# A change to a kernel

A Trainium2 kernel in raw Bass. Each change is traced through the code before it is run; then its result is given, and at the end why.

## The inputs

From the reference program:

~~~python
kernel_name = 'mk_gps_d2_gnn_r16_f355c3'
~~~

The reference program's inputs, by name, type and shape:

~~~text
x: float32 [625, 768]
src: int32 [10000]
dst: int32 [10000]
edge_type_3: int32 [10000]
node_type_3: int32 [625]
L0_gnn_node_emb: float32 [3, 128]
L0_gnn_w_rel1: float32 [3, 896, 896]
L0_gnn_w_root1: float32 [896, 896]
L0_gnn_b1: float32 [896]
L0_gnn_w_rel2: float32 [3, 896, 768]
L0_gnn_w_root2: float32 [896, 768]
L0_gnn_b2: float32 [768]
L0_gnn_w_rel3: float32 [3, 768, 768]
L0_gnn_w_root3: float32 [768, 768]
L0_gnn_b3: float32 [768]
L0_mix_W_qkv: float32 [768, 2304]
L0_mix_b_qkv: float32 [2304]
L0_mix_W_proj: float32 [768, 768]
L0_mix_b_proj: float32 [768]
L0_mix_random_features: float32 [256, 64]
L0_ffn_w_fc: float32 [192, 768]
L0_ffn_b_fc: float32 [192]
L0_ffn_w_proj: float32 [768, 192]
L0_ffn_b_proj: float32 [768]
L0_ffn_alpha_e: float32 [3]
L0_ffn_alpha_r: float32 [3]
L1_gnn_W: float32 [768, 768]
L1_gnn_b: float32 [768]
L1_mix_W_qkv: float32 [768, 2304]
L1_mix_W_proj: float32 [768, 768]
L1_mix_b_proj: float32 [768]
L1_mix_gamma: float32 [768]
L1_mix_beta: float32 [768]
L1_mix_random_features: float32 [256, 64]
L1_ffn_Wg_s: float32 [1, 768, 1536]
L1_ffn_Wu_s: float32 [1, 768, 1536]
L1_ffn_Wd_s: float32 [1, 1536, 768]
L1_ffn_Wg_r: float32 [8, 768, 1536]
L1_ffn_Wu_r: float32 [8, 768, 1536]
L1_ffn_Wd_r: float32 [8, 1536, 768]
L1_ffn_W_router: float32 [768, 8]
L1_ffn_expert_bias: float32 [8]
~~~

## The kernel

This version passes the check below. Parts that the changes do not touch are left out, as marked.

~~~python
from contextlib import ExitStack
import numpy as np
import concourse.bass as bass
from concourse import mybir
F32 = mybir.dt.float32
F32R = mybir.dt.float32r
BF16 = mybir.dt.bfloat16
F16 = mybir.dt.float16
I32 = mybir.dt.int32
U32 = mybir.dt.uint32
ALU = mybir.AluOpType
ACT = mybir.ActivationFunctionType
AX = mybir.AxisListType
P = 128
NODES = 625
TT = (NODES + P - 1) // P
TS = [min(P, NODES - P * t) for t in range(TT)]
ROWS = [(t, 0, P) for t in range(TT - 1)] + [(TT - 1, 0, 112), (TT - 1, 112, TS[TT - 1])]
HN = 314
NT = 2 * HN
D = 768
KD = D // P
EMB = 128
D1 = D + EMB
K1 = D1 // P
EDGES = 10000
EP = 125
ET = EDGES // EP
RELS = 3
# ... lines 30 to 35 left out
HP = 96
# ... lines 37 to 40 left out
RING_SLOTS = 2
def weight_view(w):
    return w.rearrange("(k p) n -> p k n", p=P)
class Ring:
    def __init__(self, k):
        self.raw = k.sb("ring_raw", [P, RING_SLOTS, WE_GNN], F32)
        self.hi = k.sb("ring_hi", [P, RING_SLOTS, WE_GNN], F32R)
        self.lo = k.sb("ring_lo", [P, RING_SLOTS, WE_GNN], F32R)
        self.loaded = [k.lasting_sem(f"ring_loaded{i}") for i in range(RING_SLOTS)]
# ... lines 50 to 52 left out
    def landed(self, g):
        return 16 * sum(self.parts[g % RING_SLOTS:g + 1:RING_SLOTS])
class Stream:
    def __init__(self, ring, chunks):
        self.ring, self.chunks, self.base = ring, chunks, len(ring.parts)
        ring.parts += [len(parts) for _, _, parts in chunks]
        self.freed = {}
        self.next = None
    def split(self, n):
        return self.ring.lo_done, self.base + n + 1
    def views(self, n):
        kt, cols, _ = self.chunks[n]
        slot = (self.base + n) % RING_SLOTS
        return [b[:, slot, 0:kt * cols].rearrange("p (k c) -> p k c", c=cols) for b in (self.ring.hi, self.ring.lo)]
def load_chunk(sp, st, n):
    g, ring = st.base + n, st.ring
    kt, cols, parts = st.chunks[n]
    if g >= RING_SLOTS:
        sp.wait_ge(ring.lo_done, g - RING_SLOTS + 1)
    dst = ring.raw[:, g % RING_SLOTS, 0:kt * cols].rearrange("p (k c) -> p k c", c=cols)
    for c0, c1, src in parts:
        sp.dma_start(dst[:, :, c0:c1], src).then_inc(ring.loaded[g % RING_SLOTS], 16)
def preload(sp, st):
    for n in range(RING_SLOTS):
        load_chunk(sp, st, n)
def stream_loads(sp, st):
    for n in range(RING_SLOTS, len(st.chunks)):
        load_chunk(sp, st, n)
    if st.next:
        preload(sp, st.next)
def ring_high(act, st, n):
    if n == len(st.chunks):
        act.wait_ge(*st.freed[n - RING_SLOTS])
        return ring_high(act, st.next, 0)
    if n >= RING_SLOTS:
        act.wait_ge(*st.freed[n - RING_SLOTS])
    g, ring = st.base + n, st.ring
    size = st.chunks[n][0] * st.chunks[n][1]
    act.wait_ge(ring.loaded[g % RING_SLOTS], ring.landed(g))
    act.activation(ring.hi[:, g % RING_SLOTS, 0:size], ring.raw[:, g % RING_SLOTS, 0:size], ACT.Copy).then_inc(ring.hi_done, 1)
def ring_low(dve, st, n):
    if n == len(st.chunks):
        return ring_low(dve, st.next, 0)
    g, ring = st.base + n, st.ring
    size = st.chunks[n][0] * st.chunks[n][1]
    raw, hi, lo = [b[:, g % RING_SLOTS, 0:size] for b in (ring.raw, ring.hi, ring.lo)]
# ... lines 99 to 105 left out
def attend_chunks(w_qkv):
    pw = weight_view(w_qkv)
    chunks = {}
    for c, n in enumerate(V_CHUNK):
        chunks[n] = (KD, 256, [(0, 256, pw[:, :, 2 * D + c * 256:2 * D + (c + 1) * 256])])
    for p, n in enumerate(PAIR_CHUNK):
        chunks[n] = (KD, 256, [(0, P, pw[:, :, p * P:(p + 1) * P]), (P, 2 * P, pw[:, :, D + p * P:D + (p + 1) * P])])
    return [chunks[n] for n in range(len(chunks))]
def square_chunks(w):
    return [one_chunk(w, 256, c * 256) for c in range(D // 256)]
def column_cuts(d_out):
    return [(c, min(256, d_out - c)) for c in range(0, d_out, 256)]
def rgcn_chunks(w_rel, w_root):
    d_in, d_out = w_root.shape
    sides, chunks = (w_rel[0], w_rel[1], w_rel[2], w_root), []
    for c, w in column_cuts(d_out):
        for group in (sides[0:2], sides[2:4]) if w == P else [(m,) for m in sides]:
            chunks.append((d_in // P, w * len(group),
                           [(w * i, w * (i + 1), weight_view(m)[:, :, c:c + w]) for i, m in enumerate(group)]))
    return chunks
def split_product(pe, out, lhs, rhs, first, last):
    for i, (a, b) in enumerate(((0, 0), (0, 1), (1, 0))):
        mm = pe.matmul(out, lhs[a], rhs[b], start=(first and i == 0), stop=(last and i == 2))
    return mm
def split_product_wide(pe, bank_pair, lhs, rhs, first, last):
    for i, (a, b) in enumerate(((0, 0), (0, 1), (1, 0))):
        for h in range(2):
            mm = pe.matmul(bank_pair[:, h, 0:HN], lhs[a], rhs(b, h),
                           start=(first and i == 0), stop=(last and i == 2))
# ... lines 135 to 167 left out
def phase_attend(k, name, second, rf=None):
    FUNC = ACT.Exp if second else ACT.Relu
    KV_SCALE = 1.0 / MF if second else 1.0 / (DH * MF)
    with ExitStack() as ctx:
        k.begin(ctx)
        st = k.streams[name]
# ... lines 174 to 222 left out
        def _(sp):
# ... lines 224 to 226 left out
            stream_loads(sp, st)
# ... lines 228 to 244 left out
        def _(pe):
            def values(c):
                pe.wait_ge(*st.split(V_CHUNK[c]))
                wh = st.views(V_CHUNK[c])
                for t in range(TT):
# ... lines 250 to 252 left out
                    for j in range(KD):
                        mm = split_product(pe, k.banks[i % 2][0:TS[t], 0:256],
# ... lines 255 to 257 left out
            def project_unit(p, u):
# ... lines 259 to 262 left out
                if u == 0:
                    pe.wait_ge(*st.split(n))
# ... lines 265 to 268 left out
                mm = split_product_wide(pe, qk_pair[a], [w[:, j, a * P:(a + 1) * P] for w in st.views(n)],
# ... lines 270 to 365 left out
            for a in range(2):
                mm = pe.transpose(k.banks[7][0:DH, a * P:(a + 1) * P], rfin[:, a, :], k.ident[:])
# ... lines 368 to 380 left out
        def _(act):
# ... lines 382 to 393 left out
            def qk_high(p, a, heads=(0, 1)):
# ... lines 395 to 400 left out
                for hd in heads:
# ... lines 402 to 404 left out
                    else:
                        ins = act.activation(dst, src, ACT.Identity, bias=bq[own(hd), a * PAIRS + p:a * PAIRS + p + 1])
# ... lines 407 to 432 left out
            for p in range(PAIRS):
# ... lines 434 to 484 left out
                if second:
                    if p >= 1:
                        act.wait_ge(s["at_out"], p)
                    for n, hd in enumerate((1, 0)):
                        act.wait_ge(s["at_mm"], 2 * p + n + 1)
                        act.activation(halves(den[own(hd), :]), num_pair(hd)[other(hd), :, 0:HN], ACT.Identity,
                                       bias=tiny[other(hd), 0:1]).then_inc(s["den_f"], 1)
# ... lines 492 to 643 left out
def phase_project(k, name, src, dst, edge_type, node_emb, node_type):
    flat = k.psum[:].rearrange("p b n -> p (b n)")
    with ExitStack() as ctx:
        k.begin(ctx)
        st = k.streams[name]
        at = k.gnn[:, RELS * TT * NT:(RELS * TT + 2 * KD) * NT].rearrange("p (j a n) -> p j a n", j=KD, a=2)
# ... lines 650 to 663 left out
        cuts = np.cumsum([0, RELS * ET, 2 * RELS * ET, ET, RELS * ET, STEPS, SW, NT, NT]).tolist()
# ... lines 665 to 714 left out
        def _(pe):
# ... lines 716 to 725 left out
            for c in range(3):
                pe.wait_ge(*st.split(c))
# ... lines 728 to 754 left out
        def _(act):
            for t in range(KD):
                act.activation(at[:, t, 0, :], at_f[:, t, :], ACT.Copy).then_inc(s["t_hi"], 1)
# ... lines 758 to 781 left out
        def _(dve):
# ... lines 783 to 811 left out
            def type_rows():
                dve.wait_ge(s["own_made"], 1)
                for g in range(1, 4):
                    rows = slice(32 * g, 32 * (g + 1))
                    ins = dve.tensor_scalar(own[rows, :], own[rows, :], -32.0 * g, None, ALU.add)
# ... lines 817 to 857 left out
            for j in range(KD):
                dve.wait_ge(s["t_hi"], j + 1)
                dve.tensor_tensor(at[:, j, 1, :], at_f[:, j, :], at[:, j, 0, :].bitcast(F32), ALU.subtract)\
# ... lines 861 to 899 left out
SW = TT * P
# ... lines 901 to 921 left out
GROUP = 8
# ... lines 923 to 928 left out
def window_pieces(n):
    first, slope = window_line(n // GROUP)
    w0, pieces = first + slope * (n % GROUP), []
# ... lines 932 to 938 left out
def phase_start(k, src, dst, edge_type, b_qkv, b_proj, rf):
    flat = k.psum[:].rearrange("p b n -> p (b n)")
    with ExitStack() as ctx:
# ... lines 942 to 967 left out
        def _(sp):
# ... lines 969 to 972 left out
            load_chunk(sp, k.streams["m0"], 0)
# ... lines 974 to 976 left out
            sp.dma_start(k.out_bias[:], b_proj.partition_broadcast(P)).then_inc(s["small_in"], 16)
            sp.dma_start(k.features_in[:], rf.rearrange("(a p) d -> p a d", p=P)).then_inc(s["small_in"], 16)
            load_chunk(sp, k.streams["m0"], 1)
# ... lines 980 to 983 left out
        def _(pool):
            pool.iota(iota_i[:], [[1, SW]], base=0, channel_multiplier=0).then_inc(s["iota_made"], 1)
            for g in range(ET // GROUP):
                first, slope = window_line(g)
                pool.iota(begin_i[:, g * GROUP:(g + 1) * GROUP], [[slope, GROUP]], base=first, channel_multiplier=0)\
# ... lines 989 to 991 left out
            pool.memset(k.ident[:], 0.0).then_inc(s["consts"], 1)
            pool.wait_ge(s["consts"], 1)
            pool.affine_select(out=k.ident[:], in_=k.ident[:], compare_op=ALU.not_equal, fill=1.0, base=0,
                               pattern=[[-1, P]], channel_multiplier=1).then_inc(s["consts"], 1)
        @block.vector
        def _(dve):
# ... lines 998 to 1003 left out
            def strips(g):
                at = slice(g * GROUP, (g + 1) * GROUP)
                columns = iota[0:EP, 0:WINDOW].rearrange("p (o w) -> p o w", o=1).broadcast_to([EP, GROUP, WINDOW])
                places = within[:, at].rearrange("p (j o) -> p j o", o=1).broadcast_to([EP, GROUP, WINDOW])
                dve.tensor_tensor(dst_hot[:, at, :], columns, places, ALU.is_equal).then_inc(s["strip"], 1)
            def low(i):
                t, j0, j1 = X_TURNS[i]
                dve.wait_ge(s["hi_done"], i + 1)
                at = slice(t * P, t * P + TS[t])
                dve.tensor_tensor(k.xt[:, j0:j1, 1, at], x_turned(j0, j1, TS[t]), k.xt[:, j0:j1, 0, at].bitcast(F32),
# ... lines 1014 to 1059 left out
        def _(act):
            def hot(n):
# ... lines 1062 to 1064 left out
                act.activation(away[:, i % 2, :], iota[0:EP, :], ACT.Abs, bias=minus[:, 0, n:n + 1]).then_inc(s["away"], 1)
                act.wait_ge(s["away"], i + 1)
                act.activation(src_hot[:, n % UNROLL, :], away[:, i % 2, :], ACT.Relu, bias=weight[:, 0, n:n + 1],
# ... lines 1068 to 1091 left out
        def _(pe):
            def turn(i):
# ... lines 1094 to 1099 left out
                for j in range(j0, j1):
                    mm = pe.transpose(k.banks[7][:, (j - j0) * P:(j - j0) * P + TS[t]], xn[0:TS[t], t, j * P:(j + 1) * P],
                                      k.ident[0:TS[t], 0:TS[t]])
# ... lines 1103 to 1108 left out
            for i in range(3):
                mm = pe.transpose(edges_t[:, i, :], edges_r[:, i, :], k.ident[0:ET, 0:ET])
# ... lines 1111 to 1129 left out
STEPS = RELS * ET // RECOUNT
def rgcn_plan(d_out):
    cuts, jobs, chunk_of, y_of, y_jobs = column_cuts(d_out), [], {}, {}, []
    chunks = 0
    for c, (_, w) in enumerate(cuts):
        groups = [(0, 1), (2, 3)] if w == P else [(0,), (1,), (2,), (3,)]
        for group in groups:
            for i, r in enumerate(group):
                chunk_of[c, r] = (chunks, i * w)
            rels = [r for r in group if r < RELS]
            if rels:
                for i, r in enumerate(rels):
                    y_of[c, r] = (len(y_jobs), i * w)
                y_jobs.append((c, rels))
            chunks += 1
        order = (("Y", 0), ("Y", 2), ("G", 0), ("G", 1), ("R", 3), ("G", 2)) if w == P else \
# ... lines 1146 to 1155 stand in the diff
        y = k.sb(f"{name}_y", [P, 2, TT, 2, 256], F32R)
        room = k.a[:].rearrange("p t d -> p (t d)")
        acc = room[:, RELS * NT:(RELS + 2) * NT].rearrange("p (m n) -> p m n", m=2)
        part = room[:, (RELS + 2) * NT:(RELS + 3) * NT]
        b = k.sb(f"{name}_b", [P, mt], F32)
        s = signals(k, name, (
            "small", "chain", "y_mm", "y_hi", "y_lo", "g_mm", "g_read", "h_f", "h_hi", "h_lo",
            "sum_mm", "sum_read", "ew_zero", "ew_mm", "ew_hi", "ew_lo"))
        if layer == 0:
# ... lines 1165 to 1168 left out
        for kind, c, r in jobs:
            if kind != "Y":
                g_at[c, r] = g_count
                g_count += cuts[c][1] // P
        y_read = {}
        for (c, r), (v, _) in y_of.items():
            y_read[v] = max(y_read.get(v, 0), g_at[c, r] + cuts[c][1] // P)
            st.freed[chunk_of[c, r][0]] = (s["y_mm"], TT * (v + 1))
        for c in range(len(cuts)):
            st.freed[chunk_of[c, RELS][0]] = (s["g_mm"], g_at[c, RELS] + cuts[c][1] // P)
        begins, seen = {}, set()
        for job in jobs:
            n = chunk_of[job[1], job[2]][0]
            if job[0] != "G" and n not in seen:
                seen.add(n)
                if layer == 0 and n + 1 < len(st.chunks):
                    begins[job] = n + 1
        ends = {chunk_of[c, r][0]: (kind, c, r) for kind, c, r in jobs if kind != "G"}
        splits = {job: n + RING_SLOTS for n, job in ends.items() if n + RING_SLOTS <= len(st.chunks)}
        block = ctx.enter_context(k.nc.Block())
        def width(c, r):
            return cuts[c][1] * len(y_jobs[y_of[c, r][0]][1])
        @block.sync
        def _(sp):
            sp.dma_start(b[:], bias.rearrange("(m p) -> p m", p=P), allow_slow_non_contiguous=True).then_inc(s["small"], 16)
            stream_loads(sp, st)
        @block.gpsimd
        def _(pool):
            k.clear_last(pool)
            if layer == 0:
# ... lines 1199 to 1206 left out
            if layer == 0:
                pool.wait_ge(k.summed, 16 * RELS)
        @block.tensor
        def _(pe):
# ... lines 1211 to 1218 left out
            def embed_products(n):
                w = st.chunks[n][1]
                pe.wait_ge(*st.split(n))
                if n >= 1:
                    pe.wait_ge(s["ew_lo"], n)
                for a, v in enumerate(st.views(n)):
                    mm = pe.matmul(k.banks[3][0:EMB_ROWS, 0:w], k.emb[:], v[:, KD, :], start=(a == 0), stop=(a == 1))
                mm.then_inc(s["ew_mm"], 1)
            if layer == 0:
# ... lines 1228 to 1230 left out
            for job in jobs:
                kind, c, r = job
                n, off = chunk_of[c, r]
                if kind == "Y":
                    w = width(c, r)
                    pe.wait_ge(*st.split(n))
                    wh = [v[:, :, off:off + w] for v in st.views(n)]
                    for t in range(TT):
# ... lines 1239 to 1245 stand in the diff
                        if layer == 0:
                            pe.wait_ge(s["ew_lo"], n + 1)
                            mm = pe.matmul(k.banks[i % 3][0:TS[t], 0:w], k.kind_rows[0:TYPE_ROWS, t * P:t * P + TS[t]],
                                           ew[0:TYPE_ROWS, n % 2, off:off + w], start=False, stop=True)
                        mm.then_inc(s["y_mm"], 1)
                        if t == EMBED_TILE and job in begins:
                            embed_products(begins[job])
                        if layer == 0 and i == 4:
                            sum_counts(2)
                    continue
                for m in range(cuts[c][1] // P):
# ... lines 1257 to 1260 left out
                    elif layer == 0:
                        pe.wait_ge(s["sum_read"], 2 * RELS)
                    if kind == "G":
                        v, col = y_of[c, r]
                        pe.wait_ge(s["y_lo"], TT * (v + 1))
# ... lines 1266 to 1271 left out
                    else:
                        pe.wait_ge(*st.split(n))
                        cols = slice(off + m * P, off + (m + 1) * P)
                        wh = [v[:, :, cols] for v in st.views(n)]
                        for j in range(full):
                            mm = split_product_wide(pe, pair, [v[:, j, :] for v in wh],
                                                    lambda b_, h: h_in(j)[:, b_, h * HN:(h + 1) * HN], j == 0, j == kt - 1)
                        if layer == 0:
                            pe.wait_ge(s["ew_lo"], n + 1)
                            for h in range(2):
                                mm = pe.matmul(pair[:, h, 0:HN], ew[0:TYPE_ROWS, n % 2, cols],
                                               k.kind_rows[0:TYPE_ROWS, h * HN:(h + 1) * HN], start=False, stop=True)
# ... lines 1284 to 1289 stand in the diff
                w = st.chunks[n][1]
                if n == 0:
                    act.wait_ge(s["ew_zero"], 1)
                if n >= 2:
                    act.wait_ge(*st.freed[n - 2])
                act.wait_ge(s["ew_mm"], n + 1)
                act.activation(ew[0:EMB_ROWS, n % 2, 0:w], k.banks[3][0:EMB_ROWS, 0:w], ACT.Copy).then_inc(s["ew_hi"], 1)
            if layer == 0:
                embed_high(0)
            ring_high(act, st, 1)
            for job in jobs:
# ... lines 1301 to 1315 left out
                if kind == "G" and r == 2:
                    for m in range(cuts[c][1] // P):
                        i = 2 * c + m
                        act.wait_ge(s["h_f"], i + 1)
                        act.activation(h_out(i)[:, 0, :], acc[:, m, :], ACT.Copy).then_inc(s["h_hi"], 1)
        @block.vector
        def _(dve):
            link = Link(dve, s["chain"])
            def inverse(r, h):
# ... lines 1325 to 1331 left out
                link(dve.tensor_tensor(k.inv[:, r, h * HN:(h + 1) * HN], cnt[:], pos[:], ALU.mult))
            def embed_low(n):
                w = st.chunks[n][1]
# ... lines 1335 to 1337 left out
            if layer == 0:
# ... lines 1339 to 1341 left out
            dve.wait_ge(s["small"], 16)
            for job in jobs:
                kind, c, r = job
                if kind == "Y":
                    v, w = y_of[c, r][0], width(c, r)
                    for t in range(TT):
                        i = TT * v + t
                        dve.wait_ge(s["y_hi"], i + 1)
                        dve.tensor_tensor(y[0:TS[t], v % 2, t, 1, 0:w], k.banks[i % 3][0:TS[t], 0:w],
                                          y[0:TS[t], v % 2, t, 0, 0:w].bitcast(F32), ALU.subtract).then_inc(s["y_lo"], 1)
                        if t == EMBED_TILE and job in begins:
                            embed_low(begins[job])
                        if layer == 0 and i in INVERSE_AT:
# ... lines 1355 to 1358 left out
                ms = cuts[c][1] // P
                for m in range(ms):
# ... lines 1361 to 1364 left out
                    if kind == "G" and r == 0:
                        if c > 0:
                            dve.wait_ge(s["h_lo"], 2 * (c - 1) + m + 1)
                        dve.tensor_tensor(halves(sum_), src, halves(k.inv[:, r, :]), ALU.mult).then_inc(s["g_read"], 1)
                        dve.wait_ge(s["g_read"], i + 1)
                    elif kind == "G":
                        dve.tensor_tensor(halves(part), src, halves(k.inv[:, r, :]), ALU.mult).then_inc(s["g_read"], 1)
# ... lines 1372 to 1381 left out
                    if kind == "G" and r == 2:
                        dve.tensor_scalar(sum_, sum_, 0.0, None, ALU.max).then_inc(s["h_f"], 1)
                        if m == ms - 1:
                            for m2 in range(ms):
                                o = 2 * c + m2
                                dve.wait_ge(s["h_hi"], o + 1)
                                dve.tensor_tensor(h_out(o)[:, 1, :], acc[:, m2, :], h_out(o)[:, 0, :].bitcast(F32),
                                                  ALU.subtract).then_inc(s["h_lo"], 1)
def turn_into(pe, k, src, t, banks):
    for j in range(KD):
        mm = pe.transpose(banks[j // 4][:, (j % 4) * P:(j % 4) * P + TS[t]], src[0:TS[t], j * P:(j + 1) * P],
                          k.ident[0:TS[t], 0:TS[t]])
# ... lines 1394 to 1397 left out
        ins = act.activation(k.xt[:, j0:j1, 0, t * P:t * P + TS[t]], src, ACT.Copy)
    return ins
def turned_low(dve, k, t, banks):
    for bank, (j0, j1) in zip(banks, ((0, 4), (4, KD))):
        src = bank[:, 0:(j1 - j0) * P].rearrange("p (j n) -> p j n", n=P)[:, :, 0:TS[t]]
        at = slice(t * P, t * P + TS[t])
        ins = dve.tensor_tensor(k.xt[:, j0:j1, 1, at], src, k.xt[:, j0:j1, 0, at].bitcast(F32), ALU.subtract)
# ... lines 1405 to 1418 left out
GELU_C = float(np.sqrt(2.0 / np.pi))
SPANS = ((0, EMBEDS[0]), (EMBEDS[0], EMBEDS[1]), (EMBEDS[1], EMBEDS[2]))
PREP_AT = 3
PREPS = 7
PARTS = ((0, 3), (3, TT))
# ... lines 1424 to 1430 stand in the diff
    LAST = len(cuts) - 1
    with ExitStack() as ctx:
        k.begin(ctx)
        st = k.streams[name]
        y = k.sb(f"{name}_y", [P, 2, TT, 2, W], F32R)
        acc = k.a[:].rearrange("p t d -> p (t d)")[:, RELS * NT:RELS * NT + TT * W].rearrange("p (t n) -> p t n", n=W)
        b = k.sb(f"{name}_b", [P, D], F32)
        inv_t = k.sb(f"{name}_inv", [P, TT, RELS], F32)
        bn3 = k.sb(f"{name}_bn", [P, TT, len(cuts), 6], F32)
# ... lines 1440 to 1447 left out
        cut = np.cumsum([0, 2 * KD * H_FF, 4 * D, 4 * NT]).tolist()
# ... lines 1449 to 1459 left out
        s = signals(k, name, (
            "small", "chain", "inv_turned", "inv_read", "y_mm", "y_hi", "y_lo", "g_mm", "g_read",
            "ffn_in", "scaled", "w_turned", "w_hi", "w_lo", "row_hi", "edge_set",
            "mv_ready", "root_ready", "shift_made", "xn_ready", "turned", "t_hi", "t_lo",
            "h_mm", "h_f", "g_in", "g_tanh", "h_g", "h_hi", "h_lo", "o_mm", "o_read",
            "mv2_ready", "root2_ready", "shift2_made", "xn2_ready", "turned2", "t2_hi", "t2_lo"))
        jobs = [(kind, c, r) for c in range(len(cuts))
                for kind, r in (("Y", 0), ("Y", 1), ("G", 0), ("Y", 2), ("G", 1), ("R", 3), ("G", 2))]
        body = jobs[:-2]
        y_at = {(c, r): RELS * c + r for c in range(len(cuts)) for r in range(RELS)}
# ... lines 1470 to 1475 left out
        for c in range(len(cuts)):
# ... lines 1477 to 1501 left out
                     half[0:HP, i:i + 1]) for i, c0, c1 in spans]
        @block.sync
        def _(sp):
            sp.dma_start(b[:], bias.partition_broadcast(P)).then_inc(s["small"], 16)
            sp.dma_start(al[:, 0:3], alpha_e.partition_broadcast(P)).then_inc(s["ffn_in"], 16)
            sp.dma_start(al[:, 3:6], alpha_r.partition_broadcast(P)).then_inc(s["ffn_in"], 16)
            sp.dma_start(pr[:], w_proj.rearrange("(k p) h -> p k h", p=P)).then_inc(s["ffn_in"], 16)
            sp.dma_start(bf[:], b_fc.rearrange("(g p) -> p g", p=HP), allow_slow_non_contiguous=True).then_inc(s["ffn_in"], 16)
            sp.wait_ge(s["inv_read"], 1)
            sp.dma_start(bp[HP:HP + 1, :], b_proj.rearrange("(o d) -> o d", o=1)).then_inc(s["ffn_in"], 16)
            sp.dma_start(fc, w_fc.rearrange("(g p) d -> p g d", p=HP)).then_inc(s["ffn_in"], 16)
            stream_loads(sp, st)
        @block.gpsimd
        def _(pool):
            k.clear_last(pool)
        @block.tensor
        def _(pe):
            def turn_weights(n):
                if n == 0:
                    pe.wait_ge(s["ffn_in"], 16 * 6)
                    pe.wait_ge(s["inv_read"], 1)
                else:
                    pe.wait_ge(s["w_lo"], n)
                if n < 3:
                    for jj in range(2):
                        for g in range(2):
                            c0, j = jj * H_FF + g * HP, 2 * n + jj
                            mm = pe.transpose(k.banks[7][:, c0:c0 + HP], fc[:, g, j * P:(j + 1) * P], k.ident[0:HP, 0:HP])
                else:
                    g, side = divmod(n - 3, 2)
                    for i in range(3):
                        mm = pe.transpose(k.banks[7][0:HP, i * P:(i + 1) * P], pr[:, 3 * side + i, g * HP:(g + 1) * HP], k.ident[:])
# ... lines 1534 to 1544 left out
            def root_tile(c, t):
# ... lines 1546 to 1548 left out
                wh = st.views(4 * c + 3)
                for j in range(kt):
                    mm = split_product(pe, g_bank(i)[0:TS[t], 0:W], [h_in(j)[:, a, t * P:t * P + TS[t]] for a in range(2)],
                                       [v[:, j, :] for v in wh], j == 0, j == kt - 1)
                mm.then_inc(s["g_mm"], 1)
            def turn_node(t):
                pe.wait_ge(s["xn_ready"], t + 1)
                if t == 0:
                    pe.wait_ge(s["y_lo"], RELS * len(cuts) * TT)
# ... lines 1558 to 1562 left out
            def hidden(u):
# ... lines 1564 to 1566 left out
                for j in range(KD):
                    mm = split_product(pe, hidden_bank(u)[0:HP, 0:c1 - c0],
# ... lines 1569 to 1571 left out
            def ffn_out(i):
                t, c = divmod(i, 2)
                if i == 0:
                    pe.wait_ge(s["edge_set"], 1)
                    pe.wait_ge(s["h_lo"], 2)
                if i == 6:
                    pe.wait_ge(s["h_lo"], 4)
                if i >= 4:
                    pe.wait_ge(s["o_read"], i - 3)
                for g in range(2):
                    rows = HP + 1 - g
                    mm = split_product(pe, out_bank(i)[0:TS[t], 0:CUT],
                                       [h[0:rows, g, a, t * P:t * P + TS[t]] for a in range(2)],
                                       [w1[0:rows, a, g, c * CUT:(c + 1) * CUT] for a in range(2)], g == 0, g == 1)
                mm.then_inc(s["o_mm"], 1)
            def turn_out(t):
                pe.wait_ge(s["xn2_ready"], t + 1)
# ... lines 1589 to 1599 stand in the diff
                    wh = st.views(4 * c + r)
                    for t in range(TT):
# ... lines 1602 to 1608 stand in the diff
                        mm.then_inc(s["y_mm"], 1)
                elif kind == "G":
                    pe.wait_ge(s["y_lo"], TT * (y_at[c, r] + 1))
                    for t in range(TT):
                        message_tile(c, r, t)
                else:
# ... lines 1615 to 1620 stand in the diff
            for t in range(3):
                root_tile(LAST, t)
            pe.wait_ge(s["y_lo"], TT * (y_at[LAST, 2] + 1))
            for t in range(3):
                message_tile(LAST, 2, t)
# ... lines 1626 to 1642 left out
        def _(act):
# ... lines 1644 to 1650 left out
            def root(n):
                t0, t1 = PARTS[n]
                act.wait_ge(s["mv_ready"], t1)
                act.activation(k.root[:, t0:t1], k.mv[:, t0:t1, 1], ACT.Sqrt, bias=eps[:, 0:1]).then_inc(s["root_ready"], 1)
            def normal(n):
                t0, t1 = PARTS[n]
                act.wait_ge(s["shift_made"], n + 1)
                for t in range(t0, t1):
# ... lines 1659 to 1661 left out
                    act.activation(xn(t)[0:ts, :], k.x[0:ts, t, :], ACT.Identity, bias=k.shift[0:ts, t:t + 1],
# ... lines 1663 to 1666 left out
            def hidden_in(u):
# ... lines 1668 to 1670 left out
                act.activation(sq[u], src, ACT.Square, bias=bf[:, g:g + 1]).then_inc(s["h_f"], 1)
                act.activation(hf[u], src, ACT.Identity, bias=bf[:, g:g + 1]).then_inc(s["h_f"], 1)
# ... lines 1673 to 1680 left out
            def root2(n):
                t0, t1 = PARTS[n]
                act.wait_ge(s["mv2_ready"], t1)
                act.activation(k.root[:, t0:t1], k.mv[:, t0:t1, 1], ACT.Sqrt, bias=eps[:, 0:1]).then_inc(s["root2_ready"], 1)
            def normal2(n):
                t0, t1 = PARTS[n]
                act.wait_ge(s["shift2_made"], n + 1)
                for t in range(t0, t1):
                    ts = TS[t]
                    act.activation(k.a[0:ts, t, :], k.x[0:ts, t, :], ACT.Identity, bias=k.shift[0:ts, t:t + 1],
# ... lines 1691 to 1695 left out
            for n, (kind, c, r) in enumerate(body):
# ... lines 1697 to 1704 left out
                if kind != "G" and 4 * c + r + RING_SLOTS <= len(st.chunks):
                    ring_high(act, st, 4 * c + r + RING_SLOTS)
# ... lines 1707 to 1739 left out
        def _(dve):
# ... lines 1741 to 1774 left out
            def message_sum(c, r, t):
# ... lines 1776 to 1778 left out
                dve.scalar_tensor_tensor(sum_, g_bank(i)[0:ts, 0:W], inv_t[0:ts, t, r:r + 1],
# ... lines 1780 to 1807 left out
            def hidden_low(u):
                c0, c1, g = UNITS_H[u]
                dve.wait_ge(s["h_hi"], u + 1)
                dve.tensor_tensor(h[0:HP, g, 1, c0:c1], hf[u], h[0:HP, g, 0, c0:c1].bitcast(F32), ALU.subtract)\
                    .then_inc(s["h_lo"], 1)
# ... lines 1813 to 1822 left out
                link(ins)
                dve.bn_aggr(k.mv[0:ts, t, :], k.bn[0:ts, t, :, :].rearrange("p h s -> p (h s)")).then_inc(s["mv2_ready"], 1)
            def scale2(n):
                dve.wait_ge(s["mv2_ready"], PARTS[n][1])
                inverse_root(dve, link, k, *PARTS[n], s["root2_ready"], n + 1).then_inc(s["shift2_made"], 1)
# ... lines 1828 to 1840 stand in the diff
                    for t in range(TT):
                        i = TT * v + t
                        dve.wait_ge(s["y_hi"], i + 1)
                        dve.tensor_tensor(y[0:TS[t], v % 2, t, 1, :], y_bank(i)[0:TS[t], 0:W],
                                          y[0:TS[t], v % 2, t, 0, :].bitcast(F32), ALU.subtract).then_inc(s["y_lo"], 1)
# ... lines 1846 to 1848 left out
                else:
                    for t in range(TT):
                        ins = message_sum(c, r, t)
                    if r == 2:
                        link(ins)
                        for t in range(TT):
                            ins = cut_stats(c, t)
# ... lines 1856 to 1861 stand in the diff
                    weights_low(n - PREP_AT)
                if n == PREP_AT + PREPS:
                    edge_rows()
            for t in range(3):
                root_sum(LAST, t)
# ... lines 1867 to 1900 left out
def gnn_block(k, I):
    with ExitStack() as ctx:
# ... lines 1903 to 1909 left out
        k.inv = k.a[:].rearrange("p t d -> p (t d)")[:, 0:RELS * NT].rearrange("p (r n) -> p r n", r=RELS)
        k.total_dram = k.nc.dram_tensor("count_total_dram", (P, TT * NT), F32).ap()
        k.kind_rows = k.sb("types_sb", [P, NT], F32R)
        k.emb = k.sb("emb_sb", [P, EMB_ROWS], F32R)
        phase_project(k, "p0", I["src"], I["dst"], I["edge_type_3"], I["L0_gnn_node_emb"], I["node_type_3"])
        hb = k.gnn[:, RELS * TT * NT:].rearrange("p (j a n) -> p j a n", j=K1, a=2)
# ... lines 1916 to 1924 stand in the diff
def phase_mix_out(k, name, b_proj, gamma, beta, x_src, bias, router, shared):
    UNITS = 3 * TT
    BANKS = 6
    with ExitStack() as ctx:
        k.begin(ctx)
        st = k.streams[name]
        room = k.sb(f"{name}_room", [P, 2 * TT * D], F32R)
        at = room[:, 0:KD * 2 * NT].rearrange("p (j a n) -> p j a n", j=KD, a=2)
# ... lines 1933 to 1937 left out
        rows = k.sb(f"{name}_rows", [P, 4, D], F32)
        bp, gm, bt, bg = [rows[:, i, :] for i in range(4)]
# ... lines 1940 to 1946 left out
        s = signals(k, name, (
            "rows_loaded", "x_loaded", "total_loaded", "chain", "shift_made", "t_hi", "t_lo", "xn_made", "u_mm", "proj_out",
            "looped", "adj_made", "deg_mm", "deg_ready", "deg_root", "dinv_made", "var_ready", "root_ready", "normed",
            "y_hi", "y_lo", "o_mm", "o_read", "router_in", "router_hi", "eps_set", "mv3_ready", "root3_ready", "shift3_made",
# ... lines 1951 to 1960 left out
        def _(sp):
            for t, r0, r1 in ROWS:
                sp.dma_start(k.x[r0:r1, t, :], x_src[t * P + r0:t * P + r1, :]).then_inc(s["x_loaded"], 16)
            for i, row in enumerate((b_proj, gamma, beta, bias)):
                sp.dma_start(rows[:, i, :], row.partition_broadcast(P)).then_inc(s["rows_loaded"], 16)
            load_chunk(sp, st, 2)
# ... lines 1967 to 1970 left out
            for n in range(3, 6):
                load_chunk(sp, st, n)
# ... lines 1973 to 1983 left out
        def _(pe):
            def bank_free(u):
                v = u - BANKS
                if v >= UNITS:
                    pe.wait_ge(s["y_lo"], v - UNITS + 1)
                elif v >= 0:
                    pe.wait_ge(s["proj_out"], v + 1)
            for u in range(2 * UNITS):
                n, t = divmod(u, TT)
                if t == 0:
                    pe.wait_ge(*st.split(n))
                wh = st.views(n)
                bank_free(u)
                src = at if u < UNITS else k.xt
                for j in range(KD):
                    if u == 0:
                        pe.wait_ge(s["t_lo"], j + 1)
                    mm = split_product(pe, unit_bank(u)[0:TS[t], 0:256],
# ... lines 2002 to 2012 left out
            pe.wait_ge(s["y_lo"], UNITS)
# ... lines 2014 to 2029 left out
        def _(act):
            def root(n):
                t0, t1 = PARTS[n]
                act.wait_ge(s["mv3_ready"], t1)
                act.activation(k.root[:, t0:t1], k.mv[:, t0:t1, 1], ACT.Sqrt, bias=eps[:, 0:1]).then_inc(s["root3_ready"], 1)
            def normal(n):
                t0, t1 = PARTS[n]
                act.wait_ge(s["shift3_made"], n + 1)
                for t in range(t0, t1):
                    ts = TS[t]
                    act.activation(y_sb[0:ts, t, :], k.x[0:ts, t, :], ACT.Identity, bias=k.shift[0:ts, t:t + 1],
# ... lines 2041 to 2044 left out
            for j in range(KD):
                act.activation(at[:, j, 0, :], at_f[:, j, :], ACT.Copy).then_inc(s["t_hi"], 1)
# ... lines 2047 to 2049 left out
            for t in range(TT):
                act.activation(y_sb[0:TS[t], t, :], k.x[0:TS[t], t, :], ACT.Identity, bias=shift[0:TS[t], t:t + 1],
# ... lines 2052 to 2062 left out
            for i in range(UNITS):
# ... lines 2064 to 2072 left out
                if ROOT_AT + 1 <= i < ROOT_AT + 1 + TT:
# ... lines 2074 to 2076 left out
                    act.activation(y_sb[0:TS[t], t, :], y_sb[0:TS[t], t, :], ACT.Identity, bias=shift[0:TS[t], t:t + 1],
# ... lines 2078 to 2088 left out
        def _(dve):
# ... lines 2090 to 2114 left out
            def y_low(i):
# ... lines 2116 to 2118 left out
                dve.scalar_tensor_tensor(y[0:TS[t], t, 1, cols], unit_bank(UNITS + i)[0:TS[t], 0:256], dinv[0:TS[t], t:t + 1],
                                         y[0:TS[t], t, 0, cols].bitcast(F32), ALU.mult, ALU.subtract).then_inc(s["y_lo"], 1)
# ... lines 2121 to 2143 left out
            for j in range(KD):
                dve.wait_ge(s["t_hi"], j + 1)
                dve.tensor_tensor(at[:, j, 1, :], at_f[:, j, :], at[:, j, 0, :].bitcast(F32), ALU.subtract)\
# ... lines 2147 to 2154 left out
            for i in range(UNITS):
# ... lines 2156 to 2161 left out
                if i == LOOPS_AT:
                    dve.wait_ge(s["total_loaded"], 16)
                    for t in range(TT):
                        ts = TS[t]
                        ins = dve.tensor_tensor(total[0:ts, t, t * P:t * P + ts], total[0:ts, t, t * P:t * P + ts],
                                                k.ident[0:ts, 0:ts], ALU.add)
# ... lines 2168 to 2229 left out
def phase_router_shared(k, name, wg, wu, wd, routed):
# ... lines 2231 to 2233 left out
    with ExitStack() as ctx:
# ... lines 2235 to 2262 left out
        before = k.sb(f"{name}_before", [P, 2, EXPERTS + 1], F32)
# ... lines 2264 to 2270 left out
        at = k.sb(f"{name}_at", [P, TT, 2], F32)
# ... lines 2272 to 2340 left out
        def _(pe):
            def views(i):
                return [w[:, i % SPL, :].rearrange("p (k c) -> p k c", c=GC) for w in (whi, wlo)]
# ... lines 2344 to 2389 left out
            def down(c):
                pe.wait_ge(s["lo_done"], 5 + c)
                wh = views(4 + c)
                for t in range(TT):
# ... lines 2394 to 2398 left out
                    for f in range(FT):
                        if i == 0:
                            pe.wait_ge(s["h_lo"], f + 1)
# ... lines 2402 to 2443 left out
        def _(act):
# ... lines 2445 to 2447 left out
            act.activation(halves(turned[:]), logit_pair[:, :, 0:HN], ACT.Identity, bias=k.router_b[:, 0:1]).then_inc(s["logits_out"], 1)
# ... lines 2449 to 2476 left out
        def _(dve):
# ... lines 2478 to 2602 left out
            def low(f):
                dve.wait_ge(s["h_hi"], f + 1)
                dve.tensor_tensor(ht[:, f, 1, :], hf[:, f % 2, :], ht[:, f, 0, :].bitcast(F32),
                                  ALU.subtract).then_inc(s["h_lo"], 1)
# ... lines 2607 to 2618 left out
            for f in range(FT):
                pair_ready(dve, f, 1)
                dve.wait_ge(s["silu"], f + 1)
                if f >= 2:
                    dve.wait_ge(s["h_lo"], f - 1)
# ... lines 2624 to 2676 left out
def phase_routed_experts(k, name, routed, shared):
    with ExitStack() as ctx:
# ... lines 2679 to 3006 left out
        def _(pe):
# ... lines 3008 to 3094 left out
            def widen_double(j, i):
# ... lines 3096 to 3107 left out
                for q in range(KD // 2):
                    rows = xs[:, 3 * (part % 2) + q, :, :]
# ... lines 3110 to 3112 left out
            def narrow_double(j, i):
# ... lines 3114 to 3122 left out
                for half in range(2):
                    cols = slice(half * DC, (half + 1) * DC)
                    for q in range(2):
                        rows = hts[:, 2 * n + q, :, :]
# ... lines 3127 to 3165 left out
def phase_shared_last(k, name, wg, wu, wd, out):
    SPL = 3
    CH = 6
    with ExitStack() as ctx:
# ... lines 3170 to 3172 left out
        after, between = RING * CH_ELEMS + SPL * WE_MOE, SPL * WE_MOE
# ... lines 3174 to 3215 left out
        def _(pe):
            def views(i):
                return [w[:, i % SPL, :].rearrange("p (k c) -> p k c", c=GC) for w in (whi, wlo)]
# ... lines 3219 to 3232 left out
            def down():
                for c in range(2):
                    wait_low(pe, 4 + c)
                    wh = views(4 + c)
                    for t in range(TT):
# ... lines 3238 to 3242 left out
                        for f in range(FT):
                            if i == 0:
                                pe.wait_ge(s["h_lo"], f + 1)
# ... lines 3246 to 3286 left out
        def _(dve):
# ... lines 3288 to 3293 left out
            for f in range(FT):
                pair_ready(dve, f, 1)
                dve.wait_ge(s["silu"], f + 1)
                if f >= 2:
                    dve.wait_ge(s["h_lo"], f - 1)
# ... lines 3299 to 3301 left out
                dve.tensor_tensor(ht[f][:, 1, :], hf[:, f % 2, :], ht[f][:, 0, :].bitcast(F32),
                                  ALU.subtract).then_inc(s["h_lo"], 1)
# ... lines 3304 to 3370 left out
        k.banks = [psum[:, b, :] for b in range(8)]
# ... lines 3372 to 3375 left out
        k.ident = k.sb("ident", [P, P], F32)
# ... lines 3377 to 3402 left out
        for st, after in zip(in_order, in_order[1:]):
# ... lines 3404 to 3439 left out
~~~

## The check

Each version is built for the chip and then run in the instruction-level simulator with its race detector on. The run must end, and the outputs must be finite and agree with the reference within bounds. A version can fail by a data race, a semaphore race, a deadlock, NaN or inf, wrong values, a read of memory that it has not written, or a refusal by the build. The simulator fills memory that was never written with NaN and refuses most reads of bytes that still belong to an earlier tile. The race detector takes semaphore waits and drains, with what follows from them, as order. Queue order serves between TensorE's matmuls and transposes, except in the row-tile case below; on another engine it does not order a compute instruction's write after an earlier compute instruction's read, whatever the distance. It also counts as data races, when nothing orders them, two engines on one PSUM bank and 32-partition quadrant, reads included; two matmuls from different row tiles of one tiling mode into one bank and quadrant; and two Pool instructions in which different Q7 cores both read or both write the same 16 partitions, the cores being counted from each operand's start partition. A wait on an engine's compute instruction covers its earlier compute instructions. Most reads of SBUF or PSUM bytes last written under another tensor's name are refused, padding included.

## Change 1, to the kernel above

~~~diff
--- before.py
+++ after.py
@@ -1146,10 +1146,19 @@
             (("Y", 0), ("Y", 1), ("G", 0), ("Y", 2), ("G", 1), ("R", 3), ("G", 2))
         jobs += [(kind, c, r) for kind, r in order]
     return cuts, jobs, chunk_of, y_of, y_jobs
-def phase_rgcn(k, name, h_in, h_out, d_in, d_out, bias, layer):
+LEAD_TILES = 3
+def lead_products(pe, k, st, rows, ready):
+    pe.wait_ge(*st.split(0))
+    w = st.views(0)
+    for t in range(LEAD_TILES):
+        for j in range(ready):
+            split_product(pe, k.banks[t][0:TS[t], 0:256], [rows(j)[:, a, t * P:t * P + TS[t]] for a in range(2)],
+                          [v[:, j, :] for v in w], j == 0, False)
+def phase_rgcn(k, name, h_in, h_out, d_in, d_out, bias, layer, led=0):
     kt, mt = d_in // P, d_out // P
     full = KD if layer == 0 else kt
     cuts, jobs, chunk_of, y_of, y_jobs = rgcn_plan(d_out)
+    ready = 2 * (len(cuts) - 1)
     with ExitStack() as ctx:
         k.begin(ctx)
         st = k.streams[name]
@@ -1239,7 +1248,7 @@
                         i = TT * y_of[c, r][0] + t
                         if i >= 3:
                             pe.wait_ge(s["y_lo"], i - 2)
-                        for j in range(full):
+                        for j in range(led if i < LEAD_TILES else 0, full):
                             mm = split_product(pe, k.banks[i % 3][0:TS[t], 0:w],
                                                [h_in(j)[:, a, t * P:t * P + TS[t]] for a in range(2)],
                                                [v[:, j, :] for v in wh], j == 0, j == kt - 1)
@@ -1284,6 +1293,9 @@
                     mm.then_inc(s["g_mm"], 1)
                     if kind == "R" and m == 0 and job in begins:
                         embed_products(begins[job])
+            pe.wait_ge(s["y_lo"], TT * len(y_jobs))
+            pe.wait_ge(s["h_lo"], ready)
+            lead_products(pe, k, st.next, h_out, ready)
         @block.scalar
         def _(act):
             def embed_high(n):
@@ -1424,7 +1436,7 @@
 CUT = 3 * P
 UNITS_H = ((0, CUT, 0), (0, CUT, 1), (CUT, NT, 0), (CUT, NT, 1))
 LAST_ROWS = [("R", 0), ("R", 1), ("R", 2), ("G", 0), ("G", 1), ("G", 2), ("R", 3), ("R", 4), ("G", 3), ("G", 4)]
-def phase_last_layer_ffn(k, name, h_in, bias, w_fc, b_fc, w_proj, b_proj, alpha_e, alpha_r):
+def phase_last_layer_ffn(k, name, h_in, bias, w_fc, b_fc, w_proj, b_proj, alpha_e, alpha_r, led):
     kt = KD
     cuts = column_cuts(D)
     W = 256
@@ -1589,11 +1601,12 @@
                 if t >= 2:
                     pe.wait_ge(s["t2_lo"], t - 1)
                 turn_into(pe, k, k.a[:, t, :], t, turn2_banks(t)).then_inc(s["turned2"], 1)
-            for t in range(TT):
-                for r in range(RELS):
-                    at = RELS * t + r
-                    mm = pe.transpose(k.banks[7][0:TS[t], at:at + 1], k.inv[0:1, r, t * P:t * P + TS[t]], k.ident[0:1, 0:1])
-            mm.then_inc(s["inv_turned"], 1)
+            def turn_inverses():
+                for t in range(TT):
+                    for r in range(RELS):
+                        at = RELS * t + r
+                        mm = pe.transpose(k.banks[7][0:TS[t], at:at + 1], k.inv[0:1, r, t * P:t * P + TS[t]], k.ident[0:1, 0:1])
+                mm.then_inc(s["inv_turned"], 1)
             for n, (kind, c, r) in enumerate(body):
                 if kind == "Y":
                     pe.wait_ge(*st.split(4 * c + r))
@@ -1602,7 +1615,7 @@
                         i = TT * y_at[c, r] + t
                         if i >= 3:
                             pe.wait_ge(s["y_lo"], i - 2)
-                        for j in range(kt):
+                        for j in range(led if i < LEAD_TILES else 0, kt):
                             mm = split_product(pe, y_bank(i)[0:TS[t], 0:W],
                                                [h_in(j)[:, a, t * P:t * P + TS[t]] for a in range(2)],
                                                [v[:, j, :] for v in wh], j == 0, j == kt - 1)
@@ -1615,6 +1628,8 @@
                     pe.wait_ge(*st.split(4 * c + 3))
                     for t in range(TT):
                         root_tile(c, t)
+                if n == 0:
+                    turn_inverses()
                 if PREP_AT <= n < PREP_AT + PREPS:
                     turn_weights(n - PREP_AT)
             pe.wait_ge(*st.split(4 * LAST + 3))
@@ -1828,13 +1843,14 @@
             def low2(t):
                 dve.wait_ge(s["t2_hi"], t + 1)
                 turned_low(dve, k, t, turn2_banks(t)).then_inc(s["t2_lo"], 1)
+            def read_inverses():
+                dve.wait_ge(s["inv_turned"], 1)
+                for t in range(TT):
+                    ins = dve.tensor_copy(inv_t[0:TS[t], t, :], k.banks[7][0:TS[t], RELS * t:RELS * (t + 1)])
+                ins.then_inc(s["inv_read"], 1)
+                dve.wait_ge(s["inv_read"], 1)
+                dve.wait_ge(s["small"], 16)
             ring_low(dve, st, 1)
-            dve.wait_ge(s["inv_turned"], 1)
-            for t in range(TT):
-                ins = dve.tensor_copy(inv_t[0:TS[t], t, :], k.banks[7][0:TS[t], RELS * t:RELS * (t + 1)])
-            ins.then_inc(s["inv_read"], 1)
-            dve.wait_ge(s["inv_read"], 1)
-            dve.wait_ge(s["small"], 16)
             for n, (kind, c, r) in enumerate(body):
                 if kind == "Y":
                     v = y_at[c, r]
@@ -1856,6 +1872,8 @@
                         link(ins)
                 if kind != "G" and 4 * c + r + RING_SLOTS <= len(st.chunks):
                     ring_low(dve, st, 4 * c + r + RING_SLOTS)
+                if n == 0:
+                    read_inverses()
                 if n == PREP_AT - 1:
                     coefficients()
                 if PREP_AT <= n < PREP_AT + PREPS:
@@ -1916,9 +1934,9 @@
         first = lambda j: k.xt[:, j, :, :]
         second = lambda j: hb[:, j, :, :]
         phase_rgcn(k, "g1", first, second, D1, D1, I["L0_gnn_b1"], 0)
-        phase_rgcn(k, "g2", second, first, D1, D, I["L0_gnn_b2"], 1)
+        phase_rgcn(k, "g2", second, first, D1, D, I["L0_gnn_b2"], 1, led=D // P)
         phase_last_layer_ffn(k, "g3", first, I["L0_gnn_b3"], I["L0_ffn_w_fc"], I["L0_ffn_b_fc"], I["L0_ffn_w_proj"],
-                             I["L0_ffn_b_proj"], I["L0_ffn_alpha_e"], I["L0_ffn_alpha_r"])
+                             I["L0_ffn_b_proj"], I["L0_ffn_alpha_e"], I["L0_ffn_alpha_r"], 2 * (len(column_cuts(D)) - 1))
 DEGREES_AT = 8
 LOOPS_AT = 6
 ROOT_AT = TT + 1
~~~

### Trace

1. The hunks, in order.
   - `rgcn_plan` tail: adds `LEAD_TILES = 3` and `lead_products`, which writes banks 0..2, columns 0:256. `phase_rgcn` gains `led` and `ready = 2 * (len(cuts) - 1)`.
   - PE Y loop of `phase_rgcn`: `j` starts at `led` for i < 3.
   - PE tail of `phase_rgcn`: waits on `y_lo` and `h_lo`, then runs `lead_products` on `st.next`.
   - `phase_last_layer_ffn`: gains `led`.
   - Its PE stream: the inverse transposes into bank 7 become `turn_inverses`, run after job n = 0.
   - Its PE Y loop: `j` starts at `led` for i < 3.
   - Its DVE stream: the copy to `inv_t`, the `inv_read` increment and the `small` wait become `read_inverses`, run at the end of job n = 0.
   - `gnn_block`: passes led 6 to g2 and 4 to g3.

2. Do the lead counts agree? For g1, d_out = 896 gives cuts 256, 256, 256, 128, so `ready` = 2·3 = 6, and g2 gets `led=D // P` = 6. For g2, d_out = 768 gives three cuts and `ready` = 4, and g3 gets 2·(3−1) = 4. Layer 1 has `full` = kt = 7, so g2 finishes j = 6 with stop. g3 has kt = 6 and finishes j = 4 and 5. The lead uses `j == 0` as start, and the later part never restarts the group. The counts match.

3. Are the rows ready? DVE increments `h_lo` once per output block in order, after `dve.wait_ge(s["h_hi"], o + 1)`. `pe.wait_ge(s["h_lo"], ready)` therefore covers both halves of blocks 0..5 in g1 and 0..3 in g2. The lead reads columns 0:384 of exactly those blocks. This closes on that wait.

4. Are banks 0..2 free? In g1 the Y jobs number 3·3 + 2 = 11, so the new wait is `y_lo` ≥ 55. In g2 they number 9, so it is 45. DVE reads `k.banks[i % 3]` after waiting for `y_hi`, so the last ACT and DVE reads of the Y banks are behind the wait. The embedding product uses bank 3. The definition of g3's `y_bank` is left out, though its `i >= 3` wait for `y_lo` ≥ i − 2 has the shape of three banks. Nothing printed contradicts a match with banks 0..2.

5. Is chunk 0 of the next stream split before the lead? g1 has 14 chunks. Chunk 12 ends at ("Y", 3, 0), and 12 + 2 = 14 ≤ 14, so `splits` asks for number 14, which `ring_high` and `ring_low` map to `st.next`, 0. `freed[12]` is a `y_mm` count met by that same job. In g1 and g2, SP reaches `preload` at the end of `stream_loads` and loads next chunks 0 and 1. The lead's `split(0)` is satisfiable inside the phase.

6. Now the start of g3, where a block has moved. The old DVE order was `ring_low(dve, st, 1)`, the wait for `inv_turned`, the copies, `inv_read` + 1, and then the body. The waits attached to the moved block are `inv_turned` ≥ 1, `inv_read` ≥ 1 and `small` ≥ 16. Consumers come later: the first "G" is job n = 2 and reads `inv_t` in `message_sum`. That read stays after n = 0, so the data order is kept.

7. Who else waits on `inv_read`? The SP stream of g3 runs `sp.wait_ge(s["inv_read"], 1)`, then the loads of `bp` and `fc`, and only then `stream_loads(sp, st)`. `stream_loads` begins with `for n in range(RING_SLOTS, len(st.chunks))`, i.e. chunk 2. The preceding phase preloaded chunks 0 and 1 only, since `preload` runs `for n in range(RING_SLOTS)` with RING_SLOTS = 2. So the load of g3's chunk 2 is issued only after `inv_read` reaches 1.

8. Does anything need chunk 2 before that? Trace n = 0, which is ("Y", 0, 0).
   - PE finishes the five tiles, using `y_lo` 1 and 2 for tiles 3 and 4. `y_mm` reaches 5, and `turn_inverses` raises `inv_turned` to 1.
   - ACT evacuates the five tiles. Then 4·0 + 0 + 2 = 2 ≤ 12 holds, so it calls `ring_high(act, st, 2)`. That waits for `ring.loaded[g % RING_SLOTS]` to reach `ring.landed(g)`. `landed` sums the parts over all chunks of that slot up to and including g. The chunk 2 DMA must therefore have finished.
   - DVE does five `y_lo` subtractions, then reaches `if kind != "G" and 4 * c + r + RING_SLOTS <= len(st.chunks): ring_low(dve, st, ...)` with argument 2. Only below that stands `if n == 0: read_inverses()`.

9. Does `ring_low(dve, st, 2)` really block? It takes `raw` and `hi` and produces `lo` for chunk 2. Its remaining lines are left out, but its inputs are the landed chunk and ACT's `hi`, whose completion signal is `hi_done` in `ring_high`. A split that did not wait for this would be unordered with ACT's write on every chunk, in a version that passes. The printed structure therefore requires DVE to wait for ACT's chunk 2 activation.

10. The cycle closes as follows. DVE in `ring_low(2)` waits for ACT's `ring_high(2)`. ACT waits for `ring.loaded` of chunk 2. SP has not issued that DMA because it waits for `inv_read` ≥ 1. `inv_read` is incremented only by `ins.then_inc(s["inv_read"], 1)` in `read_inverses`, which stands behind `ring_low(2)` on DVE. PE's early `turn_inverses` does not help, since nobody reads `inv_turned` yet.

11. Could another engine release it? PE goes on to n = 1 with chunk 1, waits on its Y banks through `y_lo`, and stops because DVE is held. The Pool stream runs `k.clear_last(pool)`, which feeds none of the waits in the ring. SP's earlier DMAs raise only `small` and `ffn_in`. No schedule alters this, since each stream is in program order here. In the version before, `inv_read` fell before the body, and the same wait on SP was harmless.

12. Weighing: the lead products close on `y_lo`, `h_lo` and `split(0)`, and the accumulation range is complete. The certain fault is the four-link wait in g3's first job, DVE to ACT to SP to DVE, met on every run. The forecast is a deadlock, with the hidden body of `ring_low` as the only small doubt.

Verdict before the run: it deadlocks (chance of passing: 3 in 100).

### Result

The version deadlocked.

~~~text
DeadlockException: Deadlock detected!
simulate(): machine quiescent with 52 timeline(s) still parked — deadlock:
  core 0 I-10576: parked on SemWait { wait: SyncWait { sync_type: semaphore, id: 222, ant_name: Some("ring_loaded0"), wait_mode: sem_ge_imm, wait_value: Some(416), wait_reg: None }, receive_overhead_ns: 8 }
  core 0 I-10812: parked on SemWait { wait: SyncWait { sync_type: semaphore, id: 224, ant_name: Some("ring_hi_done"), wait_mode: sem_ge_imm, wait_value: Some(41), wait_reg: None }, receive_overhead_ns: 7 }
[cut]
~~~

## Trying a fix

Step 10 found this cycle. g3's base is likely 38, making chunk 2 ring chunk 40: ACT's wait is `ring_loaded0` ≥ 416, DVE's `ring_hi_done` ≥ 41. The message is cut before SP. Calling `read_inverses` before `ring_low` supplies `inv_read` without chunk 2.

~~~diff
--- before.py
+++ after.py
@@ -1871,8 +1871,8 @@
                             ins = cut_stats(c, t)
                         link(ins)
+                if n == 0:
+                    read_inverses()
                 if kind != "G" and 4 * c + r + RING_SLOTS <= len(st.chunks):
                     ring_low(dve, st, 4 * c + r + RING_SLOTS)
-                if n == 0:
-                    read_inverses()
                 if n == PREP_AT - 1:
                     coefficients()
~~~

After job 0 PE runs `turn_inverses` with no need of chunk 2, so DVE gets `inv_turned`, raises `inv_read`, and SP can load chunk 2 before DVE enters `ring_low`. No count changes, and no buffer is added. The remaining risk is a fault hidden until now, in the lead's open groups in banks 0..2 or in bank 7 of g3. The printed lines show the counts matching, so a pass is likely. Chance of passing: 88 in 100.

The patched version passed the check.

The passing run confirms that raising `inv_read` ahead of `ring_low` breaks the cycle; the patched version was not run on a chip. The patch cures the fault and keeps the lead products and the later inverses. Chunk 2's load still waits for PE's part of job 0, `turn_inverses` and the copies. SP's order of loads is another place to mend. The base of 38 rests on left-out lines.

## Why change 1 failed

The rule comes from the code: each engine takes its stream in order, so a wait must not need an increment that lies behind it in a cycle. In the first kernel DVE raised `inv_read` before the body, ahead of any need for chunk 2.

A chip would hang too (not run): the Trainium skill, in "Debugging Trainium Hangs", names an unsatisfiable set of semaphore waits as a cause.

The trace in hindsight. The forecast was right, and by the real cause. Steps 7, 8 and 10 decided it. Step 7's list of waits on `inv_read` is incomplete: PE waits on it too, in `turn_weights(0)` after job n = 3, but PE stops in job n = 1, so that wait has no part in the cycle. Step 9 inferred the left-out wait in `ring_low`; the parked `ring_hi_done` wait for 41 supports that. Step 12 is false in "four-link wait": DVE to ACT, ACT to SP and SP to DVE make three. Step 4 rested on the left-out `y_bank`; the deadlock does not settle it, but the patched version keeps the same lead products and passed. The counts 6 and 4, 55 and 45, and 14 ≤ 14 hold on recount.

To carry over. When a block that increments a semaphore moves later on one engine, list every wait on that semaphore, including those on the DMA-issuing queue, and check whether anything queued behind such a wait, a load included, is needed, directly or through other engines, by anything now ahead of the moved block.
